# A change to a kernel

A Trainium2 kernel in raw Bass. Each change is traced through the code before it is run; then its result is given, and at the end why.

## The inputs

From the reference program:

~~~python
kernel_name = 'mk_adj_resnorm_d2_adj_r2_8bfd2a'
~~~

The reference program's inputs, by name, type and shape:

~~~text
x: float32 [2048, 128]
adj: float32 [2048, 2048]
L0_gnn_gat_W: float32 [3, 128, 128]
L0_gnn_gat_a: float32 [3, 256, 1]
L0_gnn_edge_Wih: float32 [384, 128]
L0_gnn_edge_Whh: float32 [384, 128]
L0_gnn_edge_bih: float32 [384]
L0_gnn_edge_bhh: float32 [384]
L0_gnn_node_Wih: float32 [384, 128]
L0_gnn_node_Whh: float32 [384, 128]
L0_gnn_node_bih: float32 [384]
L0_gnn_node_bhh: float32 [384]
L1_gnn_W: float32 [128, 128]
L1_gnn_b: float32 [128]
~~~

## The kernel

This version passes the check below. Parts that the changes do not touch are left out, as marked.

~~~python
from contextlib import ExitStack
import concourse.bass as bass
import numpy as np
from concourse import mybir
P = 128
N = 2048
HEADS = 3
NB = N // P
RING = 4
SLOTS = 2 * RING
BANK = 512
NC = N // BANK
TPC = BANK // P
BPG = N // BANK
STEPS = HEADS * TPC
ASLOT = 2
# ... lines 17 to 21 left out
ESLOT = 4
STRIP = 32
BIG = 1e30
ALPHA = 0.2
EPS = 1e-5
LEVELS = 10
STEP = 128.0
# ... lines 29 to 47 left out
def use(c, name):
    return c * len(ORDER) + ORDER.index(name)
# ... lines 50 to 53 left out
EDGE_CHUNKS = [1, 2, 3, 0]
EDGE_BANKS = {"R": 3, "H": 4, "I": 5, "Z": 6}
EDGE_OPS = 5
COLUMN_BANK = 5
EXTREME_BANK = 6
LEVEL_BANK = 7
# ... lines 60 to 87 stand in the diff
    return CELL_USES.index((c, name))
# ... lines 89 to 106 left out
def build(nc, t):
    with ExitStack() as ctx:
        def sb(name, shape, dt=F32):
            return ctx.enter_context(nc.sbuf_tensor(name, shape, dt))
        def sem(name):
            return ctx.enter_context(nc.semaphore(name))
        ring = sb("ring", [P, SLOTS, N])
        x_nat = sb("x_nat", [P, NB, P])
        xT = sb("xT", [P, N])
# ... lines 116 to 120 left out
        ident = sb("ident", [P, P])
# ... lines 122 to 126 left out
        bih = sb("bih", [P, 2, 3])
# ... lines 128 to 134 stand in the diff
        levels = sb("levels", [P, LEVELS])
        level_sel = sb("level_sel", [P, HEADS, P], BF16)
        den_sel = sb("den_sel", [P, STRIP])
# ... lines 138 to 161 left out
        total = sb("total", [P, BANK])
        x1s = sb("x1s", [P, TPC, P])
        x1T = sb("x1T", [P, BANK])
# ... lines 165 to 167 left out
        powers = sb("powers", [P, 2 * TPC])
        zero_sum = sb("zero_sum", [P, TPC])
        minus_half = sb("minus_half", [P, 2 * TPC])
        r_chunk = sb("r_chunk", [P, TPC])
        r_all = sb("r_all", [P, NB])
        def at(first, words):
            return arena[:, first:first + words]
# ... lines 175 to 191 left out
        unsat = at(12480, BANK // 2).bitcast(BF16)
# ... lines 193 to 198 stand in the diff
        x2 = at(2048, N).rearrange("p (b f) -> p b f", b=NB)
        x2n = at(4096, N).rearrange("p (b f) -> p b f", b=NB)
        shift = at(6144, NB)
        stats2 = at(6272, 6 * NB).rearrange("p (b c) -> p b c", b=NB)
        mean2, spread2, var2, rstd2 = (at(6400 + NB * k, NB) for k in range(4))
# ... lines 204 to 213 left out
        x1 = nsT[:, :].rearrange("p (b f) -> p b f", b=NB)
        gmat = supT[:, :].rearrange("p (b f) -> p b f", b=NB)
        ps = ctx.enter_context(nc.psum_tensor("ps", [P, SLOTS, BANK], F32))
        s_ps = ps[:, 6, :]
        cell = ps[:, 7, :]
        names = """x_in offdiag_in prep_in consts_in edge_in late_in load0 load1 load2 load3 load4 load5 load6 load7
# ... lines 220 to 226 stand in the diff
            minus_block minus_weight weighted block_done
# ... lines 228 to 234 stand in the diff
        block = ctx.enter_context(nc.Block())
# ... lines 236 to 248 stand in the diff
            return eng.value_load(neg_flag[0:1, 0:1], min_val=0, max_val=N * N + HEADS)
# ... lines 250 to 252 left out
        def _(sp):
# ... lines 254 to 274 left out
            for k in range(RING):
                sp.wait_ge(S["mask_mm_done"], NB - RING + k + 1)
# ... lines 277 to 287 stand in the diff
                    load(i % RING, t["adj"][i * P:(i + 1) * P, :])
# ... lines 289 to 296 left out
                def conv_block(jb):
# ... lines 298 to 302 left out
                        sp.wait_ge(S["block_done"], NB * (NC - 1) + BPG * (jb - 3 * RING + 1))
# ... lines 304 to 309 stand in the diff
                                 den_inv[STRIP * c:STRIP * c + HEADS, :]).then_inc(S["rden_stored"], 16)
                sp.wait_ge(S["rden_stored"], 16 * NC)
# ... lines 312 to 329 left out
                for jb in range(3 * RING, NB):
# ... lines 331 to 338 stand in the diff
                def load_tile(i):
                    load(i % ASLOT, t["adj"][i * P:(i + 1) * P, :])
# ... lines 341 to 399 left out
                with sp.Fori(1, NB // RING) as it:
                    for k in range(RING):
# ... lines 402 to 413 stand in the diff
# ... lines 414 to 426 left out
# ... lines 427 to 437 stand in the diff
                    pool.wait_ge(loads[RING + c], 16 * (c + 1))
# ... lines 439 to 445 stand in the diff
# ... lines 446 to 460 left out
                def keep(c):
                    pool.wait_ge(S["x1_done"], TPC * c + TPC)
                    nc.gpsimd.tensor_copy(x1[:, TPC * c:TPC * (c + 1), :], x1s[:, :, :]).then_inc(S["x1_kept"], 1)
# ... lines 464 to 477 left out
                for k in range(TPC):
                    diagonals(0, nmin_set, S["nmin_ready"], k + 1, 0, slice(k, k + 1))
                for c in range(NC):
# ... lines 481 to 487 stand in the diff
                fast()
        @block.scalar
        def _(act):
# ... lines 491 to 528 left out
# ... lines 529 to 544 stand in the diff
# ... lines 545 to 568 left out
                def cell_read(c, name):
# ... lines 570 to 575 left out
                    elif name[0] == "L":
                        h = int(name[1])
# ... lines 578 to 591 stand in the diff
# ... lines 592 to 605 left out
                for b in range(NB * NC):
# ... lines 607 to 611 left out
# ... lines 612 to 628 stand in the diff
                        act.wait_ge(S["minus_mm"], c + 1)
                        nc.scalar.activation(minus_rows[:, c * BANK:(c + 1) * BANK], ps[0:HEADS, MINUS_BANKS[c], :],
                                             ACT.Copy).then_inc(S["minus_out"], 1)
                def scale_scores(h):
                    for c in range(NC):
                        act.wait_ge(S["spread_mm"], NC * h + c + 1)
                        nc.scalar.activation(nscore[:, h, c * BANK:(c + 1) * BANK], ps[:, SPREAD_BANKS[h][c], :], ACT.Copy,
                                             scale=ALPHA).then_inc(S["scaled"], 1)
                def gate_out(c, name):
# ... lines 638 to 650 stand in the diff
                                                    ACT.Copy, scale=r_chunk[:, b:b + 1])
                    last.then_inc(S["bank_read"], 1)
# ... lines 653 to 749 left out
                for name in ORDER:
# ... lines 751 to 757 stand in the diff
                fast()
        @block.vector
        def _(dve):
            V = nc.vector
            def split(values, parts, done, count):
                for k in range(SPLIT):
                    part = parts[:, :, 1 + 6 * k:7 + 6 * k]
                    dve.wait_ge(S["u_split"], count)
                    V.tensor_copy(part, values).then_inc(S["upos_ready"], 1)
                    if k < SPLIT - 1:
                        dve.wait_ge(S["upos_ready"], done + k + 1)
                        V.tensor_tensor(values, values, part, ALU.subtract).then_inc(S["u_split"], 1)
                        count += 1
# ... lines 771 to 855 left out
            def edge_mixed(i):
# ... lines 857 to 860 left out
                dve.wait_ge(S["edge_vec"], base + 3)
                V.scalar_tensor_tensor(out=g_i[:, k, :], in0=g_z[:, k, :], scalar=1.0, in1=g_i[:, k, :], op0=ALU.add,
                                       op1=ALU.mult).then_inc(S["edge_vec"], 1)
# ... lines 864 to 878 stand in the diff
                dve.wait_ge(S["cell_vec"], base + 3)
                V.scalar_tensor_tensor(out=g_i[:, k, :], in0=g_z[:, k, :], scalar=1.0, in1=g_i[:, k, :], op0=ALU.add,
                                       op1=ALU.mult).then_inc(S["cell_vec"], 1)
                V.tensor_tensor(total[:, :], nsT[:, cols], g_h[:, k, :], ALU.add).then_inc(S["cell_vec"], 1)
                dve.wait_ge(S["cell_vec"], base + 5)
                V.scalar_tensor_tensor(out=total[:, :], in0=g_i[:, k, :], scalar=0.5, in1=total[:, :], op0=ALU.mult,
                                       op1=ALU.add).then_inc(S["cell_vec"], 1)
# ... lines 886 to 912 left out
            def variance(mean_, spread_, var_, m2a, m2b, moment, base, step, at, done):
                V.tensor_scalar(mean_, mean_, 0.5, None, ALU.mult).then_inc(S[moment], 1)
                V.scalar_tensor_tensor(out=spread_, in0=spread_, scalar=0.25, in1=spread_, op0=ALU.mult,
                                       op1=ALU.mult).then_inc(S[step], 1)
                V.tensor_tensor(var_, m2a, m2b, ALU.add).then_inc(S[step], 1)
                dve.wait_ge(S[step], at + 2)
                V.scalar_tensor_tensor(out=var_, in0=var_, scalar=1.0 / P, in1=spread_, op0=ALU.mult,
                                       op1=ALU.add).then_inc(S[step], 1)
# ... lines 921 to 966 stand in the diff
                    if b == 0:
                        dve.wait_ge(S["row_level"], HEADS)
# ... lines 969 to 987 left out
                def divide(c):
                    dve.wait_ge(S["rden_in"], 16 * (c + 1))
                    for h in range(HEADS):
# ... lines 991 to 994 left out
                        V.tensor_tensor(rden_row[:, h, :], ps[:, acc_bank(c, h), :], rden_row[:, h, :],
                                        ALU.mult).then_inc(S["acc_read"], 1)
                def invert():
                    dve.wait_ge(S["den_mm"], 1)
# ... lines 999 to 1004 stand in the diff
                V.tensor_scalar(unsat, ps[:, LEVEL_BANK, :], LIMIT, None, ALU.is_lt).then_inc(S["unsat_ready"], 1)
                dve.wait_ge(S["unsat_ready"], 1)
                V.tensor_tensor(dens, ps[:, LEVEL_BANK, :], unsat, ALU.mult).then_inc(S["dens_ready"], 1)
# ... lines 1008 to 1017 left out
                for b in range(NB * NC):
# ... lines 1019 to 1050 stand in the diff
                    dve.wait_ge(loads[rs], 16 * tile_loads(a, tile))
                    d = ring[:, rs, bass.ds(i * P, P)]
                    V.tensor_tensor(d, d, offdiag[:, :], ALU.mult).then_inc(S["prep"], 1)
# ... lines 1054 to 1157 left out
                def divide(c):
                    dve.wait_ge(S["bcast_out"], 2 * HEADS * c + 2 * HEADS)
                    for h in range(HEADS):
# ... lines 1161 to 1164 left out
                        V.tensor_tensor(g_rden_row[:, h, :], ps[:, h, :], g_rden_row[:, h, :],
# ... lines 1166 to 1181 stand in the diff
                    depths(c, 0)
# ... lines 1183 to 1213 left out
                divide(NC - 1)
# ... lines 1215 to 1221 stand in the diff
                fast()
        @block.tensor
        def _(pe):
# ... lines 1225 to 1295 left out
            pe.wait_ge(S["edge_in"], 16 * len(edge_loads))
# ... lines 1297 to 1315 stand in the diff
                    pe.wait_ge(S["terms_ready"], SPLIT)
# ... lines 1317 to 1348 left out
                def cell_use(c, name):
# ... lines 1350 to 1358 left out
                    elif name == "s":
                        for h in range(HEADS):
                            pe.wait_ge(S["acc_read"], HEADS * c + h + 1)
                            last = mm(cell, gatW[:, h, :], rden_row[:, h, :], start=h == 0, stop=h == HEADS - 1,
                                      skip_group_check=True)
# ... lines 1364 to 1378 stand in the diff
                        pe.wait_ge(S["bank_read"], cell_index(jb // TPC, "Tproj") + 1)
                    slot = jb % RING if jb < TAIL_CONV else jb - 2 * RING
                    if jb < TAIL_CONV:
                        pe.wait_ge(loads[slot], 16 * (NB // RING + NB // RING + jb // RING + 1))
                    else:
                        pe.wait_ge(loads[slot], 16 * (NC + 1))
                    return mm(ps[:, CONV_BANKS[c], :], gmat[:, jb, :], ring[:, slot, c * BANK:(c + 1) * BANK],
                              start=jb == 0, stop=stop, skip_group_check=True)
                def conv_step(n):
                    last = conv(n // NC, n % NC)
                    if n % NC == NC - 1:
                        last.then_inc(S["conv_done"], 1)
# ... lines 1391 to 1411 left out
                for n in range(EARLY_CONV * NC, TAIL_CONV * NC):
                    for k, name, at in TAIL_AT:
# ... lines 1414 to 1428 stand in the diff
                        if h == 2:
# ... lines 1430 to 1461 left out
                def cell_use(c, name):
                    need(pe, S["bank_read"], use(c, name))
                    if name[0] != "T":
# ... lines 1465 to 1469 left out
                        if g != "H":
                            last = mm(cell, wih[:, 1, gate], supT[:, cols], start=True, stop=g == "I")
# ... lines 1472 to 1478 stand in the diff
                        pe.wait_ge(S["x1_done"], TPC * c + TPC)
# ... lines 1480 to 1486 stand in the diff
                        product(c, j, first)
                        if j == 0 and not first:
# ... lines 1489 to 1541 left out
                for c in range(NC + 1):
                    if c < NC:
                        for jb in range(NB - LAST, NB):
                            last = mm(ps[:, c, :], gmat[:, jb, :], ring[:, jb % RING, c * BANK:(c + 1) * BANK],
# ... lines 1546 to 1552 stand in the diff
                fast()
def kernel(x, adj, L0_gnn_gat_W, L0_gnn_gat_a, L0_gnn_edge_Wih, L0_gnn_edge_Whh, L0_gnn_edge_bih, L0_gnn_edge_bhh,
# ... lines 1555 to 1557 left out
    C = np.ascontiguousarray
    adj = np.asarray(adj)
    x = np.asarray(x)
    eye = np.eye(P, dtype=np.float32)
# ... lines 1562 to 1568 left out
    den_sel = np.zeros((P, STRIP), np.float32)
    for c in range(NC):
        for h in range(HEADS):
            first = STRIP * c + LEVELS * h
            level_sel[first + 1:first + LEVELS, h, :] = -STEP
            den_sel[first:first + LEVELS, h] = 1.0
# ... lines 1575 to 1580 stand in the diff
        "node_WihT": C(np.asarray(L0_gnn_node_Wih).T), "node_WhhT": C(np.asarray(L0_gnn_node_Whh).T),
        "edge_bih": C(np.asarray(L0_gnn_edge_bih).reshape(3, P).T),
# ... lines 1583 to 1599 left out
~~~

## The check

Each version is built for the chip and then run in the instruction-level simulator with its race detector on. The run must end, and the outputs must be finite and agree with the reference within bounds. A version can fail by a data race, a semaphore race, a deadlock, NaN or inf, wrong values, a read of memory that it has not written, or a refusal by the build. The simulator fills memory that was never written with NaN and refuses most reads of bytes that still belong to an earlier tile.

## Change 1, to the kernel above

~~~diff
--- before.py
+++ after.py
@@ -60,28 +60,28 @@
 LOOKAHEAD = 2
 CELL_LAG = 2
 def cell_schedule():
-    uses = [(1, "L0", 8), (1, "L1", 9), (1, "L2", 10)]
+    uses = [(0, "W", 4), (1, "L0", 8), (1, "L1", 9), (1, "L2", 10)]
     for c in range(NC - 1):
         first = NB * (c + 1)
         if c:
-            uses.append((c - 1, "Tx1", first))
+            uses.append((c - 1, "Tproj", first))
         uses.append((c, "nH", first + 1))
-        if c:
-            uses.append((c - 1, "Tproj", first + 2))
         uses += [(c, "s", first + 3), (c, "nR", first + 5), (c, "nI", first + 6), (c, "nZ", first + 7)]
         if c + 2 < NC:
             uses += [(c + 2, f"L{h}", first + 8 + h) for h in range(HEADS)]
         uses.append((c, "Ttotal", first + 12))
     return uses
 CELL_AT = cell_schedule()
-TAIL_AT = [(3, "nH", 0), (2, "Tx1", 1), (2, "Tproj", 4), (3, "s", 5), (3, "nR", 8), (3, "nI", 9), (3, "nZ", 11),
-           (3, "Ttotal", 17), (3, "Tx1", 25), (3, "Tproj", 29)]
+TAIL_AT = [(3, "nH", 0), (2, "Tproj", 1), (3, "s", 5), (3, "nR", 8), (3, "nI", 9), (3, "nZ", 11), (3, "Ttotal", 17),
+           (3, "Tproj", 22)]
 CELL_USES = [(c, name) for c, name, at in CELL_AT + TAIL_AT]
-NODE_OPS = 6
+NODE_OPS = 8
+GENERAL_OPS = 6
 CONV_BANKS = [0, 1, 2, 6]
-OUT_BANKS = [3, 4, 5, 7]
+OUT_BANKS = [3, 4, 5, 7, 0]
 EARLY_CONV = 4
 TAIL_CONV = 12
+PIECES = [(0, 4), (4, 8), (8, 12), (12, 14), (14, 16)]
 def acc_bank(c, h):
     return HEADS * (c % 2) + h
 def cell_index(c, name):
@@ -128,7 +128,10 @@
         bhh = sb("bhh", [P, 2, 3])
         gate_b = sb("gate_b", [P, 2, 2])
         l1WT = sb("l1WT", [P, P])
-        l1b = sb("l1b", [1, P])
+        l1b = sb("l1b", [P, P])
+        center = sb("center", [P, P])
+        l1c = sb("l1c", [P, P])
+        scale_chunk = sb("scale_chunk", [P, TPC])
         ones_row = sb("ones_row", [1, P])
         wa = sb("wa", [P, 2, HEADS])
         sum_sel = sb("sum_sel", [ROWS, 2 * HEADS])
@@ -193,6 +196,7 @@
         dens = at(12736, BANK)
         max_row = at(6144, 2 * per_block).rearrange("p (s h c) -> p s h c", s=2, h=HEADS)
         rden_row = at(9216, per_block).rearrange("p (h c) -> p h c", h=HEADS)
+        diag_row = at(13312, N)
         den_inv = at(16384, BANK)
         sup = at(16896, BANK)
         outT = at(0, N)
@@ -220,7 +224,7 @@
             wa_mm wa_ready u_mm u_split upos_ready diag_zeroed sign_ready neg_ready mask_mm_done ns_early rows_out
             column_mm column_scaled column_ready extreme extreme_mm bound term_step term_exp terms_ready flag_step flagged
             sel_ready diag_ready ns_mm edge_mm edge_read edge_vec edge_cand
-            level_mm level_split unsat_ready dens_ready row_level den_mm den_step rden_stored rden_in
+            level_mm level_split unsat_ready dens_ready row_level den_mm den_step rden_stored rden_in diag_row_in
             spread_mm nscore_ready scaled minus_mm minus_out minus_stored minus_in0 minus_in1
             prep mask_ready rowsum_done paused plus_scored minus_step scored exp_done rden_ready nmin_ready
             group_ready diag_built bcast_mm bcast_out depth other_depth minus_depth exp_block
@@ -228,7 +232,7 @@
             acc_done acc_read s_mm s_evac gate_sum gate_ready const_ready
             cell_mm bank_read cell_vec cand_ready x1_pre x1_stat x1_moment x1_var powers_ready pow_done r_step
             x1_done x1_kept conv_done conv_out outT_done out_tr fin_sum x2_pre fin_stat fin_moment fin_step fin_var
-            pow2_done fin_shift x2_done stored""".split()
+            pow2_done fin_shift x2_done x2_last base_ready bias_ready kept_ready stored""".split()
         S = {n: sem(n) for n in names}
         loads = [S[f"load{k}"] for k in range(SLOTS)]
         minus_in = [S["minus_in0"], S["minus_in1"]]
@@ -236,13 +240,13 @@
         prep_loads = [(gatWT, t["gat_WT"].rearrange("h k f -> k h f")), (gata, t["gat_aT"]), (xT[:, :], t["xT"])]
         const_loads = [(sum_sel[:, :], t["sum_sel"]), (spread_sel, t["spread_sel"]), (ident[:, :], t["ident"]),
                        (ones[:, :], t["ones"]), (levels[:, :], t["levels"]), (level_sel_in, t["level_sel"]),
-                       (den_sel[:, :], t["den_sel"])]
+                       (den_sel[:, :], t["den_sel"]), (center[:, :], t["center"])]
         edge_loads = [(wih[:, 0, :], t["edge_WihT"]), (whh[:, 0, :], t["edge_WhhT"]),
                       (bih[:, 0, :], t["edge_bih"]), (bih[:, 1, :], t["node_bih"]),
                       (bhh[:, 0, :], t["edge_bhh"]), (bhh[:, 1, :], t["node_bhh"])]
         late_loads = [(gatW[:, :, :], t["gat_W"].rearrange("h k f -> k h f")),
                       (wih[:, 1, :], t["node_WihT"]), (whh[:, 1, :], t["node_WhhT"]),
-                      (l1WT[:, :], t["l1WT"]), (l1b[:, :], t["l1b"]), (ones_row[:, :], t["ones_row"]),
+                      (l1WT[:, :], t["l1WT"]), (l1b[:, :], t["l1b"].broadcast_to([P, P])), (ones_row[:, :], t["ones_row"]),
                       (diag[:, :], t["adj_diag"])]
         def flagged(eng):
             eng.wait_ge(S["flagged"], 1)
@@ -277,11 +281,9 @@
                 load(k, t["adj"][k * P:(k + 1) * P, :])
             for dst, src in late_loads:
                 sp.dma_start(dst, src).then_inc(S["late_in"], 16)
-            def store(c):
-                out = t["out"].rearrange("(b p) f -> p b f", p=P)
-                sp.wait_ge(S["x2_done"], TPC * (c + 1))
-                sp.dma_start(out[:, TPC * c:TPC * (c + 1), :],
-                             x2n[:, TPC * c:TPC * (c + 1), :]).then_inc(S["stored"], 16)
+            out = t["out"].rearrange("(b p) f -> p b f", p=P)
+            def store(first, last):
+                sp.dma_start(out[:, first:last, :], x2n[:, first:last, :]).then_inc(S["stored"], 16)
             def fast():
                 def sums_tile(i):
                     sp.wait_ge(S["rowsum_done"], i - RING + 1)
@@ -304,6 +306,7 @@
                     load(jb % RING if jb < 3 * RING else jb - 2 * RING, t["adjT"][jb * P:(jb + 1) * P, :])
                 for i in range(RING, 10):
                     sums_tile(i)
+                sp.dma_start(diag_row, t["diag_row"].broadcast_to([P, N])).then_inc(S["diag_row_in"], 16)
                 sp.wait_ge(S["den_step"], 2)
                 for c in range(NC):
                     sp.dma_start(t["rden_rows"][c * HEADS:(c + 1) * HEADS, :],
@@ -331,8 +334,13 @@
                     conv_block(jb)
                 for jb in range(2 * RING, 3 * RING):
                     conv_block(jb)
-                for c in range(NC):
-                    store(c)
+                for n, (first, last) in enumerate(PIECES):
+                    if n < len(PIECES) - 1:
+                        sp.wait_ge(S["x2_done"], last)
+                    else:
+                        sp.wait_ge(S["x2_last"], last - first)
+                    store(first, last)
+                sp.wait_ge(S["stored"], 16 * len(PIECES))
             def general():
                 sp.wait_ge(S["minus_out"], NC)
                 sp.dma_start(t["minus_rows"], minus_rows).then_inc(S["minus_stored"], 16)
@@ -402,12 +410,13 @@
                         sp.wait_ge(S["conv_done"], RING * it - RING + k + 1)
                         load(k, t["adjT"][bass.ds(it * (RING * P) + k * P, P), :])
                 for c in range(NC):
-                    store(c)
+                    sp.wait_ge(S["x2_done"], TPC * (c + 1))
+                    store(TPC * c, TPC * (c + 1))
+                sp.wait_ge(S["stored"], 16 * NC)
             with sp.If(flagged(sp) > 0):
                 general()
             with sp.Else():
                 fast()
-            sp.wait_ge(S["stored"], 16 * NC)
         @block.gpsimd
         def _(pool):
             nc.gpsimd.memset(minus_half[:, :], -0.5).then_inc(S["const_ready"], 1)
@@ -427,11 +436,10 @@
             def power(c):
                 pool.wait_ge(S["powers_ready"], c + 1)
                 nc.gpsimd.tensor_tensor(powers[:, :], powers[:, :], minus_half[:, :], ALU.pow).then_inc(S["pow_done"], 1)
-            def final_powers(var, out):
-                for c in range(NC):
-                    cols = slice(TPC * c, TPC * (c + 1))
-                    pool.wait_ge(S["fin_var"], c + 1)
-                    nc.gpsimd.tensor_tensor(out[:, cols], var[:, cols], minus_half[:, 0:TPC],
+            def final_powers(pieces):
+                for n, (first, last) in enumerate(pieces):
+                    pool.wait_ge(S["fin_var"], n + 1)
+                    nc.gpsimd.tensor_tensor(rstd2[:, first:last], var2[:, first:last], minus_half[:, 0:last - first],
                                             ALU.pow).then_inc(S["pow2_done"], 1)
             def fast():
                 for c in range(1, NC):
@@ -439,7 +447,7 @@
                     square_diagonal(RING + c, c).then_inc(S["diag_ready"], 1)
                     power(c - 1)
                 power(NC - 1)
-                final_powers(var2, rstd2)
+                final_powers(PIECES)
             def general():
                 def diagonals(c, values, sem_ready, count, spread, tiles=slice(0, TPC)):
                     n = tiles.stop - tiles.start
@@ -481,7 +489,7 @@
                     body(c)
                 power(NC - 1)
                 keep(NC - 1)
-                final_powers(var2, rstd2)
+                final_powers([(TPC * c, TPC * (c + 1)) for c in range(NC)])
             with pool.If(flagged(pool) > 0):
                 general()
             with pool.Else():
@@ -529,16 +537,9 @@
             def column_sums(i, slot):
                 need(act, S["rowsum_done"], i)
                 return nc.scalar.activation(scratch, ring[:, slot, :], ACT.Copy, accum_out=rowsum[:, bass.ds(i, 1)])
-            def finish(banks):
-                for c in range(NC):
-                    act.wait_ge(S["conv_out"], c + 1)
-                    nc.scalar.activation(outT[:, c * BANK:(c + 1) * BANK], ps[:, banks[c], :],
-                                         ACT.Copy).then_inc(S["outT_done"], 1)
-                for c in range(NC):
-                    act.wait_ge(S["fin_shift"], c + 1)
-                    for i in range(TPC * c, TPC * (c + 1)):
-                        nc.scalar.activation(x2n[:, i, :], x2[:, i, :], ACT.Identity, bias=shift[:, i:i + 1],
-                                             scale=rstd2[:, i:i + 1]).then_inc(S["x2_done"], 1)
+            def shifted(i):
+                nc.scalar.activation(x2n[:, i, :], x2[:, i, :], ACT.Identity, bias=shift[:, i:i + 1],
+                                     scale=rstd2[:, i:i + 1]).then_inc(S["x2_done"], 1)
             def fast():
                 def sums_tile(i):
                     act.wait_ge(loads[i % RING], 16 * (NB // RING + 1 + i // RING))
@@ -578,14 +579,17 @@
                         if c > 1:
                             act.wait_ge(S["depth"], NB * (c - 1))
                         last = nc.scalar.activation(max_row[:, c % 2, h, :], cell, ACT.Copy)
-                    elif name == "Tx1":
-                        last = nc.scalar.activation(x1T[:, :], cell, ACT.Copy)
                     else:
-                        act.wait_ge(S["r_step"], 3 * c + 3)
-                        for b in range(TPC):
-                            last = nc.scalar.activation(gmat[:, TPC * c + b, :], cell[:, b * P:(b + 1) * P],
-                                                        ACT.Copy, scale=r_chunk[:, b:b + 1])
+                        last = nc.scalar.activation(l1c[:, :], cell[:, 0:P], ACT.Copy)
                     last.then_inc(S["bank_read"], 1)
+                def scaled_bias(c):
+                    act.wait_ge(S["late_in"], 16 * len(late_loads))
+                    act.wait_ge(S["r_step"], 4 * c + 2)
+                    if c:
+                        act.wait_ge(S["bank_read"], cell_index(c - 1, "Tproj") + 1)
+                    for b in range(TPC):
+                        nc.scalar.activation(x1s[:, b, :], l1b[:, :], ACT.Copy,
+                                             scale=r_chunk[:, b:b + 1]).then_inc(S["bias_ready"], 1)
                 edge_candidate(0)
                 for i in range(RING):
                     sums_tile(i)
@@ -612,17 +616,31 @@
                     if b + LOOKAHEAD < NB * NC:
                         other_depths(b + LOOKAHEAD)
                     for k, name, at in CELL_AT:
-                        if at + CELL_LAG == b and name != "Ttotal":
+                        if at + CELL_LAG == b and name[0] != "T":
                             cell_read(k, name)
+                    if c > 1 and j == 1:
+                        scaled_bias(c - 2)
                     if c and j == 10:
                         candidate(c - 1)
                 for k, name, at in TAIL_AT:
-                    if name == "Ttotal":
+                    if name == "Tproj" and k == NC - 2:
+                        scaled_bias(k)
+                    if name[0] == "T":
                         continue
                     cell_read(k, name)
-                    if (k, name) == (3, "nI"):
+                    if name == "nI":
                         candidate(NC - 1)
-                finish(CONV_BANKS)
+                scaled_bias(NC - 1)
+                for n, (first, last) in enumerate(PIECES):
+                    c = first // TPC
+                    act.wait_ge(S["conv_out"], c + 1)
+                    nc.scalar.activation(outT[:, first * P:last * P],
+                                         ps[:, CONV_BANKS[c], first * P - c * BANK:last * P - c * BANK],
+                                         ACT.Copy).then_inc(S["outT_done"], 1)
+                for n, (first, last) in enumerate(PIECES[:-1]):
+                    act.wait_ge(S["fin_shift"], n + 1)
+                    for i in range(first, last):
+                        shifted(i)
             def general():
                 def minus_rows_out():
                     for c in range(NC):
@@ -638,13 +656,13 @@
                     act.wait_ge(S["cell_mm"], use(c, name) + 1)
                     gate(1, 1, name[1], cell).then_inc(S["bank_read"], 1)
                 def candidate(c):
-                    act.wait_ge(S["cell_vec"], NODE_OPS * c + 2)
+                    act.wait_ge(S["cell_vec"], GENERAL_OPS * c + 2)
                     nc.scalar.activation(g_h[:, 1, :], g_r[:, 1, :], ACT.Tanh).then_inc(S["cand_ready"], 1)
                 def x1T_out(c):
                     act.wait_ge(S["cell_mm"], use(c, "Tx1") + 1)
                     nc.scalar.activation(x1T[:, :], cell, ACT.Copy).then_inc(S["bank_read"], 1)
                 def proj_out(c):
-                    act.wait_ge(S["r_step"], 3 * c + 3)
+                    act.wait_ge(S["r_step"], 4 * c + 4)
                     act.wait_ge(S["cell_mm"], use(c, "Tproj") + 1)
                     for b in range(TPC):
                         last = nc.scalar.activation(row(gmat[:, bass.ds(TPC * c + b, 1), :]), cell[:, b * P:(b + 1) * P],
@@ -751,7 +769,14 @@
                     cell_out(NC - 1, name)
                     if name == "nI":
                         candidate(NC - 1)
-                finish(list(range(NC)))
+                for c in range(NC):
+                    act.wait_ge(S["conv_out"], c + 1)
+                    nc.scalar.activation(outT[:, c * BANK:(c + 1) * BANK], ps[:, c, :],
+                                         ACT.Copy).then_inc(S["outT_done"], 1)
+                for c in range(NC):
+                    act.wait_ge(S["fin_shift"], c + 1)
+                    for i in range(TPC * c, TPC * (c + 1)):
+                        shifted(i)
             with act.If(flagged(act) > 0):
                 general()
             with act.Else():
@@ -864,15 +889,15 @@
                 dve.wait_ge(S["edge_vec"], base + 4)
                 V.scalar_tensor_tensor(out=nsT[:, cols], in0=g_i[:, k, :], scalar=0.5, in1=g_h[:, k, :],
                                        op0=ALU.mult, op1=ALU.add).then_inc(S["edge_vec"], 1)
-            def gated(c, k, last_read):
+            def gated(c, k, last_read, ops):
                 dve.wait_ge(S["bank_read"], last_read + 1)
                 V.scalar_tensor_tensor(out=g_r[:, k, :], in0=g_r[:, k, :], scalar=1.0, in1=g_h[:, k, :], op0=ALU.add,
                                        op1=ALU.mult).then_inc(S["cell_vec"], 1)
-                dve.wait_ge(S["cell_vec"], NODE_OPS * c + 1)
+                dve.wait_ge(S["cell_vec"], ops * c + 1)
                 V.scalar_tensor_tensor(out=g_r[:, k, :], in0=g_r[:, k, :], scalar=0.5, in1=g_i[:, k, :], op0=ALU.mult,
                                        op1=ALU.add).then_inc(S["cell_vec"], 1)
-            def mixed(c, k, last_read):
-                base, cols = NODE_OPS * c, bass.ds(c * BANK, BANK)
+            def mixed(c, k, last_read, ops):
+                base, cols = ops * c, bass.ds(c * BANK, BANK)
                 dve.wait_ge(S["cand_ready"], c + 1)
                 V.tensor_tensor(g_i[:, k, :], xT[:, cols], g_h[:, k, :], ALU.subtract).then_inc(S["cell_vec"], 1)
                 dve.wait_ge(S["bank_read"], last_read + 1)
@@ -921,46 +946,36 @@
                 dve.wait_ge(S[step], at + 3)
                 dve.wait_ge(S[moment], base + 2 if moment == "x1_moment" else base + 1)
                 V.tensor_scalar(var_, var_, EPS, None, ALU.add).then_inc(S[done], 1)
-            def normalise(c, rows):
+            def norm_factors(c, rows_scale):
+                V.tensor_scalar(zero_sum[:, :], zero_sum[:, :], -1.0, 1.0, ALU.mult, ALU.add).then_inc(S["r_step"], 1)
                 dve.wait_ge(S["pow_done"], c + 1)
+                dve.wait_ge(S["r_step"], 4 * c + 1)
+                V.tensor_tensor(r_chunk[:, :], powers[:, TPC:2 * TPC], zero_sum[:, :], ALU.mult).then_inc(S["r_step"], 1)
+                dve.wait_ge(S["r_step"], 4 * c + 2)
+                V.tensor_tensor(rows_scale, r_chunk[:, :], powers[:, 0:TPC], ALU.mult).then_inc(S["r_step"], 1)
+                V.tensor_copy(r_all[:, bass.ds(TPC * c, TPC)], r_chunk[:, :]).then_inc(S["r_step"], 1)
+            def normalise(rows):
                 for b in range(TPC):
                     V.tensor_scalar(rows[:, b, :], rows[:, b, :], mean[:, b:b + 1], powers[:, b:b + 1], ALU.subtract,
                                     ALU.mult).then_inc(S["x1_done"], 1)
-                V.tensor_scalar(zero_sum[:, :], zero_sum[:, :], -1.0, 1.0, ALU.mult, ALU.add).then_inc(S["r_step"], 1)
-                dve.wait_ge(S["r_step"], 3 * c + 1)
-                V.tensor_tensor(r_chunk[:, :], powers[:, TPC:2 * TPC], zero_sum[:, :], ALU.mult).then_inc(S["r_step"], 1)
-                dve.wait_ge(S["r_step"], 3 * c + 2)
-                V.tensor_copy(r_all[:, bass.ds(TPC * c, TPC)], r_chunk[:, :]).then_inc(S["r_step"], 1)
-            def shift_chunk(c):
-                tiles = slice(TPC * c, TPC * (c + 1))
-                dve.wait_ge(S["pow2_done"], c + 1)
+            def shift_piece(n, first, last):
+                tiles = slice(first, last)
+                dve.wait_ge(S["pow2_done"], n + 1)
                 V.scalar_tensor_tensor(out=shift[:, tiles], in0=mean2[:, tiles], scalar=-1.0, in1=rstd2[:, tiles],
                                        op0=ALU.mult, op1=ALU.mult).then_inc(S["fin_shift"], 1)
-            def finish(banks):
-                for c in range(NC):
-                    tiles = slice(TPC * c, TPC * (c + 1))
-                    xc = x2[:, tiles, :].rearrange("p b f -> p (b f)")
-                    dve.wait_ge(S["out_tr"], c + 1)
-                    V.tensor_tensor(xc, ps[:, banks[c], :], gmat[:, tiles, :].rearrange("p b f -> p (b f)"),
-                                    ALU.add).then_inc(S["fin_sum"], 1)
-                    dve.wait_ge(S["fin_sum"], c + 1)
-                    for i in range(TPC * c, TPC * (c + 1)):
-                        V.scalar_tensor_tensor(out=x2[:, i, :], in0=x2[:, i, :], scalar=r_all[:, i:i + 1], in1=x1[:, i, :],
-                                               op0=ALU.mult, op1=ALU.add).then_inc(S["x2_pre"], 1)
-                    for i in range(TPC * c, TPC * (c + 1)):
-                        dve.wait_ge(S["x2_pre"], i + 1)
-                        V.bn_stats(stats2[:, i, :], x2[:, i, :]).then_inc(S["fin_stat"], 1)
-                    dve.wait_ge(S["fin_stat"], TPC * (c + 1))
-                    V.tensor_tensor(mean2[:, tiles], stats2[:, tiles, 1], stats2[:, tiles, 4],
-                                    ALU.add).then_inc(S["fin_moment"], 1)
-                    V.tensor_tensor(spread2[:, tiles], stats2[:, tiles, 1], stats2[:, tiles, 4],
-                                    ALU.subtract).then_inc(S["fin_moment"], 1)
-                    dve.wait_ge(S["fin_moment"], 3 * c + 2)
-                    variance(mean2[:, tiles], spread2[:, tiles], var2[:, tiles], stats2[:, tiles, 2], stats2[:, tiles, 5],
-                             "fin_moment", 3 * c + 2, "fin_step", 3 * c, "fin_var")
-                    if c:
-                        shift_chunk(c - 1)
-                shift_chunk(NC - 1)
+            def final_moments(n, first, last):
+                tiles = slice(first, last)
+                for i in range(first, last):
+                    dve.wait_ge(S["x2_pre"], i + 1)
+                    V.bn_stats(stats2[:, i, :], x2[:, i, :]).then_inc(S["fin_stat"], 1)
+                dve.wait_ge(S["fin_stat"], last)
+                V.tensor_tensor(mean2[:, tiles], stats2[:, tiles, 1], stats2[:, tiles, 4],
+                                ALU.add).then_inc(S["fin_moment"], 1)
+                V.tensor_tensor(spread2[:, tiles], stats2[:, tiles, 1], stats2[:, tiles, 4],
+                                ALU.subtract).then_inc(S["fin_moment"], 1)
+                dve.wait_ge(S["fin_moment"], 3 * n + 2)
+                variance(mean2[:, tiles], spread2[:, tiles], var2[:, tiles], stats2[:, tiles, 2], stats2[:, tiles, 5],
+                         "fin_moment", 3 * n + 2, "fin_step", 3 * n, "fin_var")
             def fast():
                 def depths(b):
                     c, j = block_of(b)
@@ -999,6 +1014,31 @@
                     V.tensor_scalar(den_inv, ps[:, LEVEL_BANK, :], TINY, None, ALU.max).then_inc(S["den_step"], 1)
                     dve.wait_ge(S["den_step"], 1)
                     V.reciprocal(den_inv, den_inv).then_inc(S["den_step"], 1)
+                def turned_rows(c):
+                    cols = slice(c * BANK, (c + 1) * BANK)
+                    dve.wait_ge(S["diag_row_in"], 16)
+                    dve.wait_ge(S["cell_vec"], NODE_OPS * c + 6)
+                    V.tensor_tensor(x1T[:, :], total[:, :], diag_row[:, cols], ALU.mult).then_inc(S["cell_vec"], 1)
+                    dve.wait_ge(S["cell_vec"], NODE_OPS * c + 7)
+                    V.tensor_tensor(x1T[:, :], x1T[:, :], xT[:, cols], ALU.add).then_inc(S["cell_vec"], 1)
+                def projected(c):
+                    dve.wait_ge(S["bias_ready"], TPC * c + TPC)
+                    dve.wait_ge(S["r_step"], 4 * c + 4)
+                    dve.wait_ge(S["cell_mm"], cell_index(c, "Tproj") + 1)
+                    for b in range(TPC):
+                        V.scalar_tensor_tensor(out=gmat[:, TPC * c + b, :], in0=cell[:, b * P:(b + 1) * P],
+                                               scalar=scale_chunk[:, b:b + 1], in1=x1s[:, b, :], op0=ALU.mult,
+                                               op1=ALU.add).then_inc(S["bank_read" if b == TPC - 1 else "base_ready"], 1)
+                def keep(c, rows):
+                    normalise(rows)
+                    dve.wait_ge(S["bank_read"], cell_index(c, "Tproj") + 1)
+                    dve.wait_ge(S["base_ready"], 3 * c + 3)
+                    dve.wait_ge(S["x1_done"], TPC * (c + 1))
+                    for b in range(TPC):
+                        V.scalar_tensor_tensor(out=rows[:, b, :], in0=gmat[:, TPC * c + b, :], scalar=r_chunk[:, b:b + 1],
+                                               in1=rows[:, b, :], op0=ALU.mult, op1=ALU.add).then_inc(S["kept_ready"], 1)
+                def rows_of(c):
+                    return x1[:, TPC * c:TPC * (c + 1), :]
                 edge_gated(0)
                 edge_mixed(0)
                 dve.wait_ge(S["level_split"], 1)
@@ -1019,32 +1059,54 @@
                     c, j = block_of(b)
                     if b:
                         weigh(b)
-                    if c and j == 0 and c > 1:
-                        normalise(c - 2, x1[:, TPC * (c - 2):TPC * (c - 1), :])
+                    if j == 0 and c > 1:
+                        norm_factors(c - 2, scale_chunk[:, :])
                     if b + LOOKAHEAD < NB * NC:
                         depths(b + LOOKAHEAD)
                     if not c:
                         continue
-                    rows = x1[:, TPC * (c - 1):TPC * c, :]
                     if j == 2:
                         divide(c - 1)
+                        if c > 1:
+                            projected(c - 2)
+                    if j == 5 and c > 1:
+                        keep(c - 2, rows_of(c - 2))
                     if j == 9:
-                        gated(c - 1, 0, cell_index(c - 1, "nI"))
+                        gated(c - 1, 0, cell_index(c - 1, "nI"), NODE_OPS)
                     if j == 11:
-                        mixed(c - 1, 0, cell_index(c - 1, "nZ"))
+                        mixed(c - 1, 0, cell_index(c - 1, "nZ"), NODE_OPS)
+                        turned_rows(c - 1)
                     if j == 14:
                         dve.wait_ge(S["cell_mm"], cell_index(c - 1, "Ttotal") + 1)
-                        residual(c - 1, rows, cell_index(c - 1, "Ttotal"), False)
-                normalise(NC - 2, x1[:, TPC * (NC - 2):TPC * (NC - 1), :])
+                        residual(c - 1, rows_of(c - 1), cell_index(c - 1, "Ttotal"), False)
+                norm_factors(NC - 2, scale_chunk[:, :])
                 c = NC - 1
-                rows = x1[:, TPC * c:TPC * NC, :]
                 divide(c)
-                gated(c, 0, cell_index(c, "nI"))
-                mixed(c, 0, cell_index(c, "nZ"))
+                projected(c - 1)
+                keep(c - 1, rows_of(c - 1))
+                gated(c, 0, cell_index(c, "nI"), NODE_OPS)
+                mixed(c, 0, cell_index(c, "nZ"), NODE_OPS)
+                turned_rows(c)
                 dve.wait_ge(S["cell_mm"], cell_index(c, "Ttotal") + 1)
-                residual(c, rows, cell_index(c, "Ttotal"), False)
-                normalise(c, rows)
-                finish(OUT_BANKS)
+                residual(c, rows_of(c), cell_index(c, "Ttotal"), False)
+                norm_factors(c, scale_chunk[:, :])
+                projected(c)
+                keep(c, rows_of(c))
+                dve.wait_ge(S["kept_ready"], NB)
+                for n, (first, last) in enumerate(PIECES):
+                    dve.wait_ge(S["out_tr"], n + 1)
+                    for i in range(first, last):
+                        V.scalar_tensor_tensor(out=x2[:, i, :], in0=ps[:, OUT_BANKS[n], i % TPC * P:(i % TPC + 1) * P],
+                                               scalar=r_all[:, i:i + 1], in1=x1[:, i, :], op0=ALU.mult,
+                                               op1=ALU.add).then_inc(S["x2_pre"], 1)
+                    final_moments(n, first, last)
+                    if n:
+                        shift_piece(n - 1, *PIECES[n - 1])
+                first, last = PIECES[-1]
+                dve.wait_ge(S["pow2_done"], len(PIECES))
+                for i in range(first, last):
+                    V.tensor_scalar(x2n[:, i, :], x2[:, i, :], mean2[:, i:i + 1], rstd2[:, i:i + 1], ALU.subtract,
+                                    ALU.mult).then_inc(S["x2_last"], 1)
             def general():
                 def prepare(a, tile):
                     i, rs = TPC * a + tile, tile_slot(a, tile)
@@ -1166,16 +1228,17 @@
                                         ALU.mult).then_inc(S["acc_read"], 1)
                 def node_cell(c, step):
                     if step == 0:
-                        gated(c, 1, use(c, "nI"))
+                        gated(c, 1, use(c, "nI"), GENERAL_OPS)
                     elif step == 1:
-                        mixed(c, 1, use(c, "nZ"))
+                        mixed(c, 1, use(c, "nZ"), GENERAL_OPS)
                     elif step == 2:
                         if isinstance(c, int):
                             dve.wait_ge(S["x1_kept"], c)
                         dve.wait_ge(S["cell_mm"], use(c, "Ttotal") + 1)
                         residual(c, x1s, use(c, "Ttotal"), True)
                     else:
-                        normalise(c, x1s)
+                        norm_factors(c, scale_chunk[:, :])
+                        normalise(x1s)
                 def body(c, first, last_chunk):
                     if first:
                         dve.wait_ge(S["minus_stored"], 16)
@@ -1215,7 +1278,20 @@
                 for step in range(4):
                     node_cell(NC - 1, step)
                 dve.wait_ge(S["x1_kept"], NC)
-                finish([4 + c for c in range(NC)])
+                for c in range(NC):
+                    tiles = slice(TPC * c, TPC * (c + 1))
+                    xc = x2[:, tiles, :].rearrange("p b f -> p (b f)")
+                    dve.wait_ge(S["out_tr"], c + 1)
+                    V.tensor_tensor(xc, ps[:, 4 + c, :], gmat[:, tiles, :].rearrange("p b f -> p (b f)"),
+                                    ALU.add).then_inc(S["fin_sum"], 1)
+                    dve.wait_ge(S["fin_sum"], c + 1)
+                    for i in range(TPC * c, TPC * (c + 1)):
+                        V.scalar_tensor_tensor(out=x2[:, i, :], in0=x2[:, i, :], scalar=r_all[:, i:i + 1], in1=x1[:, i, :],
+                                               op0=ALU.mult, op1=ALU.add).then_inc(S["x2_pre"], 1)
+                    final_moments(c, TPC * c, TPC * (c + 1))
+                    if c:
+                        shift_piece(c - 1, TPC * (c - 1), TPC * c)
+                shift_piece(NC - 1, TPC * (NC - 1), NB)
             with dve.If(flagged(dve) > 0):
                 general()
             with dve.Else():
@@ -1297,19 +1373,12 @@
             pe.wait_ge(S["column_ready"], 1)
             pe.wait_ge(S["bound"], 1)
             edge_gates(0)
-            def out_transposes(c, bank):
-                pe.wait_ge(S["outT_done"], c + 1)
-                for b in range(TPC):
-                    last = nc.tensor.transpose(ps[:, bank, b * P:(b + 1) * P],
-                                               outT[:, c * BANK + b * P:c * BANK + (b + 1) * P], ident[:, :])
+            def out_transposes(n, first, end, bank):
+                pe.wait_ge(S["outT_done"], n + 1)
+                for i in range(first, end):
+                    last = nc.tensor.transpose(ps[:, bank, i % TPC * P:(i % TPC + 1) * P], outT[:, i * P:(i + 1) * P],
+                                               ident[:, :])
                 last.then_inc(S["out_tr"], 1)
-            def project_rows():
-                for b in range(TPC):
-                    mm(cell[:, b * P:(b + 1) * P], x1T[:, b * P:(b + 1) * P], l1WT[:, :], start=True, stop=False,
-                       skip_group_check=True)
-                    last = mm(cell[:, b * P:(b + 1) * P], ones_row[:, :], l1b[:, :], start=False, stop=True,
-                              skip_group_check=True)
-                return last
             def fast():
                 def level_denominators():
                     pe.wait_ge(S["const_ready"], 3)
@@ -1364,15 +1433,15 @@
                     elif name[0] == "L":
                         last = row_levels(c, int(name[1]), cell)
                     elif name == "Ttotal":
+                        pe.wait_ge(S["cell_vec"], NODE_OPS * c + 6)
+                        for b in range(TPC):
+                            last = nc.tensor.transpose(cell[:, b * P:(b + 1) * P], total[:, b * P:(b + 1) * P], ident[:, :])
+                    elif name == "W":
+                        last = mm(cell[:, 0:P], center[:, :], l1WT[:, :], start=True, stop=True)
+                    else:
                         pe.wait_ge(S["cell_vec"], NODE_OPS * (c + 1))
                         for b in range(TPC):
-                            last = nc.tensor.transpose(cell[:, b * P:(b + 1) * P], total[:, b * P:(b + 1) * P], ident[:, :])
-                    elif name == "Tx1":
-                        pe.wait_ge(S["x1_done"], TPC * c + TPC)
-                        for b in range(TPC):
-                            last = nc.tensor.transpose(cell[:, b * P:(b + 1) * P], x1[:, TPC * c + b, :], ident[:, :])
-                    else:
-                        last = project_rows()
+                            last = mm(cell[:, b * P:(b + 1) * P], x1T[:, b * P:(b + 1) * P], l1c[:, :], start=True, stop=True)
                     last.then_inc(S["cell_mm"], 1)
                 def conv(jb, c, stop=False):
                     if c == 0 and jb % TPC == 0:
@@ -1414,15 +1483,16 @@
                         if at == n - EARLY_CONV * NC:
                             cell_use(k, name)
                     conv_step(n)
+                pe.wait_ge(S["bank_read"], cell_index(NC - 1, "Tproj") + 1)
+                pe.wait_ge(S["acc_read"], HEADS * NC)
                 for c in range(NC):
-                    if c == 0:
-                        pe.wait_ge(S["bank_read"], cell_index(NC - 1, "Tproj") + 1)
                     for jb in range(TAIL_CONV, NB):
                         last = conv(jb, c, jb == NB - 1)
                     last.then_inc(S["conv_out"], 1)
                     if c:
-                        out_transposes(c - 1, OUT_BANKS[c - 1])
-                out_transposes(NC - 1, OUT_BANKS[NC - 1])
+                        out_transposes(c - 1, *PIECES[c - 1], OUT_BANKS[c - 1])
+                for n in range(NC - 1, len(PIECES)):
+                    out_transposes(n, *PIECES[n], OUT_BANKS[n])
             def general():
                 def spread_scores(h):
                     for c in range(NC):
@@ -1472,7 +1542,7 @@
                         if g != "I":
                             last = mm(cell, whh[:, 1, gate], xT[:, cols], start=g == "H", stop=True)
                     elif name == "Ttotal":
-                        pe.wait_ge(S["cell_vec"], NODE_OPS * (c + 1))
+                        pe.wait_ge(S["cell_vec"], GENERAL_OPS * (c + 1))
                         for b in range(TPC):
                             last = nc.tensor.transpose(cell[:, b * P:(b + 1) * P], total[:, b * P:(b + 1) * P], ident[:, :])
                     elif name == "Tx1":
@@ -1480,7 +1550,11 @@
                         for b in range(TPC):
                             last = nc.tensor.transpose(cell[:, b * P:(b + 1) * P], x1s[:, b, :], ident[:, :])
                     else:
-                        last = project_rows()
+                        for b in range(TPC):
+                            mm(cell[:, b * P:(b + 1) * P], x1T[:, b * P:(b + 1) * P], l1WT[:, :], start=True, stop=False,
+                               skip_group_check=True)
+                            last = mm(cell[:, b * P:(b + 1) * P], ones_row[:, :], l1b[0:1, :], start=False, stop=True,
+                                      skip_group_check=True)
                     last.then_inc(S["cell_mm"], 1)
                 def body(c, first, last_chunk):
                     for j in range(NB):
@@ -1546,7 +1620,7 @@
                                       start=False, stop=jb == NB - 1, skip_group_check=True)
                         last.then_inc(S["conv_out"], 1)
                     if c:
-                        out_transposes(c - 1, 3 + c)
+                        out_transposes(c - 1, TPC * (c - 1), TPC * c, 3 + c)
             with pe.If(flagged(pe) > 0):
                 general()
             with pe.Else():
@@ -1575,6 +1649,8 @@
     arrays = {
         "x": C(x), "xT": C(x.T), "adj": C(adj), "adjT": C(adj.T),
         "adj_diag": C(adj.diagonal().reshape(NB, P).T),
+        "diag_row": C(adj.diagonal().reshape(1, N)),
+        "center": eye - np.float32(1.0 / P),
         "gat_W": C(L0_gnn_gat_W), "gat_WT": C(np.asarray(L0_gnn_gat_W).transpose(0, 2, 1)),
         "gat_aT": C(np.asarray(L0_gnn_gat_a).reshape(HEADS, 2, P).transpose(2, 0, 1)),
         "edge_WihT": C(np.asarray(L0_gnn_edge_Wih).T), "edge_WhhT": C(np.asarray(L0_gnn_edge_Whh).T),
~~~

### Trace

1. Hunks in order.
- Schedule: adds `(0, "W", 4)`, drops Tx1, moves Tproj; NODE_OPS 8, GENERAL_OPS 6, a fifth out bank, PIECES.
- Buffers: `l1b` becomes [P, P]; new `center`, `l1c`, `scale_chunk`; `diag_row` at arena 13312.
- Semaphores: `diag_row_in`, `x2_last`, `base_ready`, `bias_ready`, `kept_ready`.
- SP: loads broadcast `l1b` and `diag_row`; stores five pieces; the `stored` wait moves into each branch.
- Pool: `final_powers` by piece.
- ACT: reads W into `l1c`, adds `scaled_bias`, drops Tx1/Tproj reads, splits the outT copies.
- DVE: `norm_factors`, `turned_rows`, `projected`, `keep`, a piecewise finish.
- PE: W and Tproj matmuls, piecewise transposes. The general branch keeps its path with renamed counts.
- Host: adds `diag_row` and `center`.

2. Does the algebra hold? `center` is symmetric, so `mm(cell[:, 0:P], center, l1WT)` gives (I - 1/P)·l1WT, and x1·l1c equals (x1 - mean)·W^T. `scale_chunk` is r times the first half of `powers`, and `scaled_bias` writes r·b, so `projected` gives r·(norm(x1)·W^T + b), the old gmat. Old finish: r·(ps + gmat) + x1. New: `keep` puts x1 + r·gmat in rows, and finish adds r·ps. These agree. `turned_rows` forms total·diag + x; the matching body of `residual` is left out.

3. cell_vec counts. gated 2, mixed 4 (its own waits are base+3 and base+5), turned_rows 2: eight. For c=0 Ttotal waits 6, the second turned op waits 7, Tproj waits 8. For c=3 the values are 30, 31, 32. General uses GENERAL_OPS in gated, mixed, candidate and Ttotal: six. The counts fit.

4. Cell order for PSUM bank 7. W is index 0; Tproj(0) is at 32, nH(1) at 33. bank_read now comes from ACT or DVE. Can two increments race? General's `need(pe, S["bank_read"], use(c, name))` shows the one-use-at-a-time pattern; the fast head of `cell_use` is left out. Under it only one reader is outstanding. In `projected` three increments go to `base_ready` and only b=3 to bank_read, so one per use remains.

5. Can nH(1) at 33 starve? It needs DVE's `projected(0)` at b=34, after weigh(34), depths(36) and divide(1). Formerly it needed ACT's Tx1 read at b=34, which also came after other_depths(36). `projected(0)` waits bias_ready 4, from ACT at b=33, which waits r_step 2, from DVE at b=32. It waits cell_mm of Tproj(0), which PE issues at 32 once DVE's residual at b=30 and cell_vec 8 from b=27 are in. No cycle among printed lines; weigh's buffer waits are left out.

6. Tail. PE: nH(3) at 0, Tproj(2) at 1. DVE: norm_factors(2), divide(3), projected(2), keep(2), gated(3). ACT: nH read, scaled_bias(2) (r_step 10 from norm_factors(2), bank_read of Tproj(1)), then the s read. s at 5 waits bank_read of Tproj(2) and acc_read, both already ahead on DVE. conv rows 8 to 11 begin at 16 and need Tproj(2); Tproj(3) is at 22 with ACT's scaled_bias(3) after nZ. It progresses.

7. Reuse of small buffers. x1s: ACT overwrites after bank_read of Tproj(c-1), the increment on its last reader. r_chunk: norm_factors(c) follows projected(c-1), which waited bias_ready, so ACT's reads are over. keep(c-1) on DVE also reads r_chunk; the write waits r_step 4c+1, from a DVE op issued after keep, and DVE is a strict FIFO. x1T: the rewrite comes after projected(c-1) saw cell_mm for the PE read. mean and powers: keep(c-2) at j=5 precedes residual(c-1) at j=14, and keep waits x1_done.

8. zero_sum now flips before `dve.wait_ge(S["pow_done"], c + 1)`. Is its producer complete? The writer, in residual, is left out. `variance` waits step at+3 and moment base+2 before its last op, so earlier-issued DVE work, in the FIFO, is complete by then. The Trainium skill warns that the drain alone does not make a same-engine read-after-write safe; these waits are what serves, provided zero_sum is written before variance. The second half of powers must be ready before that last op too, which points that way.

9. gmat. projected(c) writes supT chunk c after cell_mm of Tproj(c). conv waits bank_read of Tproj(jb // TPC), on the last of four in-order DVE writes. keep waits base_ready 3c+3 too. Closed.

10. Finish banks. conv accumulates in 0, 1, 2, 6; transposes go to 3, 4, 5, 7, 0. PE first waits bank_read of Tproj(3), freeing 7, and acc_read 12, freeing 3 to 5. Piece 4 into bank 0 waits outT_done 5, after ACT's copy out of bank 0. The Trainium skill says two engines on one bank and quadrant at once raise a collision. While PE writes bank 0 no other engine uses it, since DVE waits out_tr 5. Piece 3 copies bank 6 columns 0:256, piece 4 256:512, both ACT, after conv_out 4.

11. Finish counts. fin_stat waits 4, 8, 12, 14, 16; fin_moment 3n+2 then 3n+3; fin_var one per piece; pow2_done 1 to 5; fin_shift 1 to 4 for n = 1 to 4. ACT does tiles 0 to 13 (x2_done 14), DVE tiles 14 and 15 (x2_last 2). SP waits 4, 8, 12, 14, then 2; stored 80. General: four stores, 64. kept_ready reaches 16.

12. New inputs. l1c: written by ACT at b=6, before L0's use. `center` is in const_loads. l1WT comes with late_in; no printed PE wait precedes W at 4, and the fast prologue and cell_use head are left out, so this stays unsettled. Likewise bank 7's last denominator read, in `invert`, against W: where invert is called is not shown. diag_row spans 13312 to 15360: clear of dens (to 13248) and den_inv (from 16384), but the arena lines 175 to 191 are left out.

13. Space grows by 512 + 512 + 16 bytes; l1b already took 512 in each partition. The total cannot be formed. Operands are legal: Tproj reads PSUM as one input with an SBUF second, and bias and scale are [P, 1] pointers.

14. Nothing printed fails. The riskiest access is W at block 4, reading l1WT and writing bank 7 earlier than any former cell use; the next is the diag_row region. For the moved Tproj read, `pe.wait_ge(S["cell_vec"], NODE_OPS * (c + 1))` and the bank_read wait close it. The forecast is a pass, with a race through W as the main alternative.

Verdict before the run: it passes the check (chance of passing: 72 in 100).

### Result

The version passed the check. It also gave the right result on a Trainium2 chip.

## Why change 1 passed

A near version failed with a data race:

~~~text
PsumBankConflict: PSUM bank conflict (core 0): Activation READ(ps) and the earlier PE WRITE(ps) both use PSUM bank 6, partitions 0-31, and nothing orders them: the earlier instruction is PE instruction #802 and engine Activation is only synchronized with PE instructions through #794.
Prior Instruction I-9605 :  PE Matmult wait:S[load7]>=80 out=[dt.float32@ps_set+3328:[[4096, 128], [1, 256]]] in=[dt.float32@ring_set+16128:[[16384, 128], [1, 256]], dt.float32@supT_set+1920:[[2048, 128], [1, 128]]] start_tensor_calc=False stop_tensor_calc=True tile_size=(128, 128) tile_position=(0, 0)  update:S[conv_out]++1
[cut]
~~~

From that version to this one (the hunks that bear on the fault; one other is left out):

~~~diff
--- before.py
+++ after.py
@@ -79,5 +79,5 @@
 GENERAL_OPS = 6
 CONV_BANKS = [0, 1, 2, 6]
-OUT_BANKS = [3, 4, 5, 7]
+OUT_BANKS = [3, 4, 5, 7, 0]
 EARLY_CONV = 4
 TAIL_CONV = 12
@@ -633,6 +633,6 @@
                 scaled_bias(NC - 1)
                 for n, (first, last) in enumerate(PIECES):
-                    act.wait_ge(S["conv_out"], n + 1)
                     c = first // TPC
+                    act.wait_ge(S["conv_out"], c + 1)
                     nc.scalar.activation(outT[:, first * P:last * P],
                                          ps[:, CONV_BANKS[c], first * P - c * BANK:last * P - c * BANK],
@@ -1095,8 +1095,7 @@
                 dve.wait_ge(S["kept_ready"], NB)
                 for n, (first, last) in enumerate(PIECES):
-                    c = first // TPC
                     dve.wait_ge(S["out_tr"], n + 1)
                     for i in range(first, last):
-                        V.scalar_tensor_tensor(out=x2[:, i, :], in0=ps[:, OUT_BANKS[c], i * P - c * BANK:(i + 1) * P - c * BANK],
+                        V.scalar_tensor_tensor(out=x2[:, i, :], in0=ps[:, OUT_BANKS[n], i % TPC * P:(i % TPC + 1) * P],
                                                scalar=r_all[:, i:i + 1], in1=x1[:, i, :], op0=ALU.mult,
                                                op1=ALU.add).then_inc(S["x2_pre"], 1)
@@ -1453,6 +1452,6 @@
                     else:
                         pe.wait_ge(loads[slot], 16 * (NC + 1))
-                    return mm(ps[:, CONV_BANKS[c], cols], gmat[:, jb, :],
-                              ring[:, slot, c * BANK + cols.start:c * BANK + cols.stop], start=jb == 0, stop=stop, skip_group_check=True)
+                    return mm(ps[:, CONV_BANKS[c], :], gmat[:, jb, :], ring[:, slot, c * BANK:(c + 1) * BANK],
+                              start=jb == 0, stop=stop, skip_group_check=True)
                 def conv_step(n):
                     last = conv(n // NC, n % NC)
@@ -1487,13 +1486,12 @@
                 pe.wait_ge(S["bank_read"], cell_index(NC - 1, "Tproj") + 1)
                 pe.wait_ge(S["acc_read"], HEADS * NC)
-                for n, (first, end) in enumerate(PIECES):
-                    c = first // TPC
-                    cols = slice(first * P - c * BANK, end * P - c * BANK)
+                for c in range(NC):
                     for jb in range(TAIL_CONV, NB):
-                        last = conv(jb, c, jb == NB - 1, cols)
+                        last = conv(jb, c, jb == NB - 1)
                     last.then_inc(S["conv_out"], 1)
-                    if n:
-                        out_transposes(n - 1, *PIECES[n - 1], OUT_BANKS[PIECES[n - 1][0] // TPC])
-                out_transposes(len(PIECES) - 1, *PIECES[-1], OUT_BANKS[NC - 1])
+                    if c:
+                        out_transposes(c - 1, *PIECES[c - 1], OUT_BANKS[c - 1])
+                for n in range(NC - 1, len(PIECES)):
+                    out_transposes(n, *PIECES[n], OUT_BANKS[n])
             def general():
                 def spread_scores(h):
~~~

The easiest place to break was the end of the fast branch, where chunk 3 is split into pieces (12, 14) and (14, 16) that share PSUM bank 6. In the passing version PE runs `for c in range(NC)` with whole-bank `conv(jb, c, jb == NB - 1)`. ACT waits `act.wait_ge(S["conv_out"], c + 1)`, so both pieces wait for 4. No later PE instruction in that branch writes bank 6.

The near version convolved piece by piece, and ACT waited for `n + 1`. At n = 3, conv_out 4 released the read of columns 0:256. PE still had four transposes of piece 2 and four matmuls of piece 4 to run. The message fits: the PE write starts at 3328 = 6·512 + 256 and is 256 wide. ACT is synchronized through #794, and 794 + 4 + 4 = 802.

The deciding rule is in the Trainium skill's PSUM page and in the message: order goes by bank × quadrant, not by column.

The transposes likely had the same fault in the near version (inferred from the diff; the printed message does not name them). Pieces 3 and 4 both went to bank 7, so DVE could read one while PE wrote the other. `OUT_BANKS = [3, 4, 5, 7, 0]` separates them.

The trace in hindsight. Step 10 decided the case: it puts both bank-6 copies "after conv_out 4" and sends piece 4's transposes to bank 0 after outT_done 5. Step 14 named W and `diag_row` as riskiest, whereas the near version broke at bank 6.

Step 2 rested on the unprinted body of `residual`, step 8 on where `zero_sum` is written, and step 12 on the head of `cell_use`, the call of `invert` and the arena lines. The pass settles for the simulated run that these gave no race or wrong value, and the chip run gave the right result. Neither shows the left-out lines. The message names no run of the general branch.

To carry over. When a finish is cut into pieces smaller than a PSUM bank, check that a reader of one piece waits for the last PE write to the whole bank, or that PE's later write to that bank waits for the reader. Disjoint columns do not separate two engines.
